# A change to a kernel

A Trainium2 kernel in raw Bass. Each change is traced through the code before it is run; then its result is given, and at the end why.

## The inputs

From the reference program:

~~~python
kernel_name = 'mk_conv_seq_d2_conv_nchw256_8c8d96'
~~~

The reference program's inputs, by name, type and shape:

~~~text
x: float32 [4, 256, 64, 64]
L0_conv_w1: float32 [128, 256, 7, 7]
L0_conv_b1: float32 [128]
L0_conv_w2: float32 [49, 128, 1, 1]
L0_conv_b2: float32 [49]
L1_conv_w1: float32 [64, 256, 1, 1]
L1_conv_g1: float32 [64]
L1_conv_b1: float32 [64]
L1_conv_w2: float32 [64, 64, 3, 3]
L1_conv_g2: float32 [64]
L1_conv_b2: float32 [64]
L1_conv_w3: float32 [256, 64, 1, 1]
L1_conv_g3: float32 [256]
L1_conv_b3: float32 [256]
~~~

## The kernel

This version passes the check below. Parts that the changes do not touch are left out, as marked.

~~~python
from contextlib import ExitStack
import numpy as np
import concourse.bass as bass
from concourse import mybir
F32 = mybir.dt.float32
F32R = mybir.dt.float32r
ALU = mybir.AluOpType
ACT = mybir.ActivationFunctionType
AX_X = mybir.AxisListType.X
P = 128
B, C, H, W = 4, 256, 64, 64
CB = C // P
K = 7
KK = K * K
KP = KK - 1
MID0 = 128
SH, SW = H // 2, W // 2
SPX = SH * SW
HALF = SPX // 2
HR = SH // 2
PAD = K // 2
NT = SH // 4
MID1 = 64
STEPS = 4 * B
EPS = 1e-5
PAIRS = 2 * B
XC = W + 2 * PAD + 2
XLEN = SH * XC + 6
NF = K * KP
BANK = 10 * KP
# ... lines 31 to 58 left out
LAG = 3
# ... lines 60 to 86 left out
def build(nc, x, w1, b1, w2, b2, v1, g1, c1, v2, g2, c2, v3, g3, c3, out):
# ... lines 88 to 91 left out
    with top:
        def sem(name):
            return top.enter_context(nc.semaphore(name))
        def sb(stack, name, shape, dt=F32):
            return stack.enter_context(nc.sbuf_tensor(name, shape, dt))
        ps = top.enter_context(nc.psum_tensor("ps", [P, 8, 512], F32))
        psR = [ps[:, 3, :], ps[:, 4, :]]
# ... lines 99 to 101 left out
        gavg = sb(top, "gavg", [P, P])
        stats1 = sb(top, "stats1", [MID1, 2 * STEPS, 6])
        bn = sb(top, "bn", [P, 8])
# ... lines 105 to 117 left out
        bias = sb(l0r, "bias", [P, BANK])
# ... lines 119 to 131 left out
        v1raw = sb(l0a, "v1raw", [MID1, C])
# ... lines 133 to 140 left out
        xT_hi = sb(l0b, "xT_hi", [P, XT_SLOTS, C], F32R)
        xT_lo = sb(l0b, "xT_lo", [P, XT_SLOTS, C], F32R)
        band_hi = sb(l0b, "band_hi", [P, 4, WIN, SW], F32R)
        band_lo = sb(l0b, "band_lo", [P, 4, WIN, SW], F32R)
        x1 = sb(l0b, "x1", [P, CB, HALF])
        x1_hi = sb(l0b, "x1_hi", [P, CB, HALF], F32R)
        x1_lo = sb(l0b, "x1_lo", [P, CB, HALF], F32R)
        y1 = sb(l0b, "y1", [MID1, 2, HALF])
# ... lines 149 to 152 left out
        raw = sb(l0b, "raw", [P, NT, PXB])
# ... lines 154 to 156 left out
        l1 = ExitStack()
        y = sb(l1, "y", [P, 8, SPX])
        v3_hi = sb(l1, "v3_hi", [P, 2, C], F32R)
        v3_lo = sb(l1, "v3_lo", [P, 2, C], F32R)
        stats = sb(l1, "stats", [P, 16, 6])
        sums = sb(l1, "sums", [P, 8])
        gm = sb(l1, "gm", [P, 16])
# ... lines 164 to 178 stand in the diff
        h1_hi = sb(h1s, "h1_hi", [P, B, 2, SH + 1, SW + 2], F32R)
        h1_lo = sb(h1s, "h1_lo", [P, B, 2, SH + 1, SW + 2], F32R)
        v3raw = sb(h1s, "v3raw", [P, CB, 2, MID1])
        vraw = ExitStack()
        v2raw = sb(vraw, "v2raw", [P, 2, MID1 * 9])
        vraw.close()
        vT = sb(h1s, "vT", [P, C])
        cov = sb(h1s, "cov", [P, P])
        quad = sb(h1s, "quad", [P, C])
# ... lines 188 to 193 stand in the diff
        x1in = sb(l1, "x1in", [P, 7, 4, SPX])
        hT = sb(l1, "hT", [P, 2, 4, 2 * P], F32R)
        l1.close()
        def x1_place(u):
            return y[:, 4:8, :] if u == 6 else x1in[:, (2, 3, 4, 5, 6, 1, None, 0)[u], :, :]
        def out_place(u):
            place = x1_place(u - 1) if u else y[:, 0:4, :]
            return place.rearrange("p i e -> p (i e)").rearrange("p (r c) -> p r c", c=W)
        zeroed, consts, masked = sem("zeroed"), sem("consts"), sem("masked")
        small_loaded, bn_loaded, w1_loaded = sem("small_loaded"), sem("bn_loaded"), [sem(f"w1_loaded{i}") for i in range(3)]
        w2_loaded = sem("w2_loaded")
        bands_zero, edge_done = sem("bands_zero"), sem("edge_done")
        prep_pe, prep_dve = sem("prep_pe"), sem("prep_dve")
        weff_done, whi_done, wf_done, wlo_done = sem("weff_done"), sem("whi_done"), sem("wf_done"), sem("wlo_done")
        v1_hi_done, v1_lo_done = sem("v1_hi_done"), sem("v1_lo_done")
        wmade, wsum_hi_done, wsum_lo_done = sem("wmade"), sem("wsum_hi_done"), sem("wsum_lo_done")
        stage_zero, product_done, staged = sem("stage_zero"), sem("product_done"), sem("staged")
        x_loaded = [sem(f"x_loaded{i}") for i in range(XBUFS)]
        pads_done, a_done, b_done, c_done = sem("pads_done"), sem("a_done"), sem("b_done"), sem("c_done")
        sig_dve, sig_pool, sig_step = sem("sig_dve"), sem("sig_pool"), sem("sig_step")
        sig_hi_done, sig_lo_done, chunk_done = sem("sig_hi_done"), sem("sig_lo_done"), sem("chunk_done")
        comb_done, spilled, add_done = sem("comb_done"), sem("spilled"), sem("add_done")
        max_done, sub_done, exp_done = sem("max_done"), sem("sub_done"), sem("exp_done")
        norm_done, probs_done = sem("norm_done"), sem("probs_done")
        scattered, raw_loaded = [sem("scattered0"), sem("scattered1")], [sem("raw_loaded0"), sem("raw_loaded1")]
        bt_done, band_hi_done, band_lo_done = sem("bt_done"), sem("band_hi_done"), sem("band_lo_done")
        xq_loaded = [sem("xq_loaded0"), sem("xq_loaded1")]
        raw2_loaded = sem("raw2_loaded")
        xq2_loaded = [sem(f"xq2_loaded{i}") for i in range(4)]
        xt_done, xT_hi_done, xT_lo_done = sem("xt_done"), sem("xT_hi_done"), sem("xT_lo_done")
        unit_done, x1_hi_done, x1_done, x1_lo_done = sem("unit_done"), sem("x1_hi_done"), sem("x1_done"), sem("x1_lo_done")
        y_done, yhalf_done, y1_done = sem("y_done"), sem("yhalf_done"), sem("y1_done")
        y1_stat = sem("y1_stat")
        x1_stored, y1_stored = [sem("x1_stored0"), sem("x1_stored1")], [sem("y1_stored0"), sem("y1_stored1")]
# ... lines 228 to 234 stand in the diff
        hT_ps, hT_hi_done, hT_lo_done, gram_done = sem("hT_ps"), sem("hT_hi_done"), sem("hT_lo_done"), sem("gram_done")
        quad_ps, sums_ps = sem("quad_ps"), sem("sums_ps")
        f_done, f_added, f_out = sem("f_done"), sem("f_added"), sem("f_out")
        x1_back = [sem(f"x1_back{u}") for u in range(8)]
        out_stored = sem("out_stored")
        block = top.enter_context(nc.Block())
        def schedule(q):
            conv = q // 2 if q < 2 * PAIRS else None
            first = SLOTS * q
            image = q - LAG if 0 <= q - LAG < STEPS else None
            tail = q - LAG - 1 if 0 <= q - LAG - 1 < STEPS else None
            coming = q - LAG + 1 if 0 <= q - LAG + 1 < STEPS else None
            soft = q // 2 - 1 if q % 2 == 0 and 0 <= q // 2 - 1 < PAIRS else None
            return conv, first, image, tail, coming, soft
        def image_parts(q, part):
            if q == LAG:
# ... lines 251 to 254 left out
        def positions(flat, off, step):
            return bass.AP(tensor=flat.tensor, offset=flat.offset + off,
                           ap=[list(flat.ap[0]), [step, 4 * JN], [4 * JN * step, 8], [1, 2]])
        def packed(flat):
            return flat.rearrange("p (m g b) -> p m g b", g=8, b=2)
        def every_fourth(flat, t):
            return flat[:, 2 * t:2 * t + 8 * SH * JN - 6].rearrange("p (m b) -> p m b", b=2)[:, ::4, :]
# ... lines 262 to 269 left out
        def last_unit(t):
            return max(i for i, (h, tt) in enumerate(UNITS) if tt == t)
# ... lines 272 to 299 left out
        def wait_xT(eng, g, pt):
# ... lines 301 to 307 left out
            if before >= 0:
                eng.wait_ge(unit_done, len(UNITS) * (before // NT) + last_unit(before % NT) + 1)
# ... lines 310 to 357 left out
        def turn_bank_at(kind, g, i):
            return turns[turn_of[kind, g, i]][3]
# ... lines 360 to 382 left out
        PIECES = [(0, 0, HR + 1), (1, 0, HR + 1), (0, HR + 1, SH), (1, HR + 1, SH)] + [(i, 0, SH) for i in range(2, 8)]
        def h1_part(h1, i, a, r0, r1):
            return h1[64 * a:64 * a + 64, i // 2, i % 2, a + r0:a + r1, 1:SW + 1]
        def y_part(i, a, r0, r1):
            return y[64 * a:64 * a + 64, i, r0 * SW:r1 * SW].rearrange("p (r c) -> p r c", c=SW)
# ... lines 388 to 420 left out
        def _(sp):
# ... lines 422 to 517 left out
            def half(q):
# ... lines 519 to 531 left out
                last = q == 2 * PAIRS - 1
# ... lines 533 to 574 left out
            for h in range(2):
                sp.wait_ge(x1_stored[h], 16 * STEPS)
# ... lines 577 to 579 left out
            sp.wait_ge(y1_stat, 2 * STEPS)
            for h in range(2):
                sp.wait_ge(y1_stored[h], 16 * STEPS // 2)
            for u in range(5):
                load_x1(u)
            sp.wait_ge(c2_done, 16)
# ... lines 586 to 590 left out
            sp.wait_ge(bn_dve, BN3_READ)
# ... lines 592 to 596 left out
        def _(pool):
# ... lines 598 to 607 left out
            pool.memset(bias[:, :], 0.0).then_inc(consts, 1)
# ... lines 609 to 617 left out
            def signal(k):
# ... lines 619 to 625 left out
                pool.tensor_tensor(whole[:, k % TBUFS, :].rearrange("p (m b) -> p m b", b=2), two[:, :, 1, :], two[:, :, 0, :],
                                   ALU.add if point == ONE else ALU.subtract).then_inc(sig_pool, 1)
# ... lines 628 to 631 left out
            def c_of(i):
                pool.wait_ge(b_done, i + 1)
                n = SH * XC // 2
                for j in range(2):
# ... lines 636 to 638 left out
                    pool.tensor_tensor(a, b, a, ALU.subtract).then_inc(c_done, 1)
# ... lines 640 to 664 left out
            for k in range(NCHUNK):
                slot(k)
            pool.wait_ge(chunk_done, NCHUNK)
            pool.wait_ge(sig_lo_done, NCHUNK)
            for t in (v2_hi, v2_lo, v3_hi, v3_lo):
                pool.memset(t[:, :, :].bitcast(F32), 0.0).then_inc(corners, 1)
            pool.wait_ge(corners, 4)
# ... lines 672 to 690 stand in the diff
            for i in range(8):
                pool.wait_ge(centered, 2 * i + 2)
                pool.tensor_tensor(h2_lo[:, i, :], y[:, i, :], h2_hi[:, i, :].bitcast(F32), ALU.subtract
                                   ).then_inc(h2_lo_done, 1)
        @block.scalar
        def _(act):
            def copy(dst, src):
                return act.activation(dst, src, ACT.Copy)
# ... lines 699 to 701 left out
            for kb in range(CB):
                copy(v1pack[:, kb, 0:MID1], psXT[:, kb * MID1:(kb + 1) * MID1]).then_inc(v1_hi_done, 1)
            act.wait_ge(consts, 11)
            def sig_hi(k):
# ... lines 706 to 708 left out
                copy(split(k, 0), positions(whole[:, k % TBUFS, :], 0, 2)).then_inc(sig_hi_done, 1)
            def whole_hi(i):
                cb, j = divmod(i, len(WHOLES))
                act.wait_ge(wmade, MADE[6] * cb + WHOLE_AT[j])
                copy(w_hi[:, cb, WHOLES[j], :], wsum[:, i % 3, :]).then_inc(wsum_hi_done, 1)
            def stage_copy(i):
# ... lines 715 to 717 left out
                copy(stage(i)[0:64 + KP, :], stage_ps(i)[0:64 + KP, :]).then_inc(staged, 1)
            def column(i):
                cb, v = divmod(i, K)
                act.wait_ge(weff_done, i + 1)
                if v in DIRECT:
                    copy(taps_of(w_hi[:, cb, DIRECT[v], :]), column_ps(i)).then_inc(whi_done, 1)
                if cb:
                    act.wait_ge(wmade, MADE[3] if v <= 3 else MADE[6])
                copy(taps_of(wf[:, v, :]), column_ps(i)).then_inc(wf_done, 1)
# ... lines 727 to 761 left out
            def x_hi(g, h):
# ... lines 763 to 765 left out
                for cb in range(CB):
                    copy(x1_of(g, h)[1][:, cb, :], psX(g, h)[cb]).then_inc(x1_hi_done, 1)
            def x_out(g, h):
                if g >= DRAIN:
                    act.wait_ge(x1_stored[h], 16 * g)
                elif h == 1 and g < DRAIN - 1:
                    act.wait_ge(x1_stored[0], 16 * (g + 1))
                elif h == 0 and g:
                    act.wait_ge(x1_stored[1], 16 * g)
                for cb in range(CB):
                    if late(g, h):
                        act.wait_ge(x1_lo_done, 4 * g + 2 * h + cb + 1)
                    copy(x1_of(g, h)[0][:, cb, :], psX(g, h)[cb]).then_inc(x1_done, 1)
                act.wait_ge(x1_done, 4 * g + 2 * h + 2)
                act.dma_start(x1_dram[g][:, :, h * HALF:(h + 1) * HALF].rearrange("b p e -> p b e"),
                              x1_of(g, h)[0][:, :, :]).then_inc(x1_stored[h], 16)
            def xT(g, pt):
                act.wait_ge(xt_done, x_count(g, pt))
                wait_xT(act, g, pt)
                copy(xT_pair(g, pt)[0], turn_bank("x", g, pt).rearrange("p (t c) -> p t c", c=C)).then_inc(xT_hi_done, 1)
            def bandhi(g, t):
                act.wait_ge(bt_done, NT * g + t + 1)
                wait_slot(act, g, t)
                lo, hi = band_cols(t)
                copy(by_fours(band_at(g, t)[0][:, band_rows(t), :]), window_of(turn_bank("band", g, t)[:, lo:hi])).then_inc(band_hi_done, 1)
            def yhalf(g, h):
                act.wait_ge(y_done, 2 * g + h + 1)
                if g > DRAIN:
                    act.wait_ge(y1_stored[g % 2], 16 * (g // 2))
                elif 0 < g < DRAIN:
                    act.wait_ge(y1_stored[(g - 1) % 2], 16 * ((g + 1) // 2))
                copy(y1_of(g)[:, h, :], turn_bank("proj", g, h)[MID1:P, :]).then_inc(yhalf_done, 1)
            def exponentials(s):
                act.wait_ge(sub_done, s + 1)
                act.activation(probs[:, :, :, 0], smx[:, 1, :].rearrange("p (w r) -> p w r", r=4), ACT.Exp, scale=-1.0).then_inc(exp_done, 1)
# ... lines 801 to 839 left out
            def half(q):
                conv, first, image, tail, coming, soft = schedule(q)
                for part in range(2 * SLOTS + 1):
                    if part == 0 and tail is not None:
                        x_hi(tail, 1)
                        x_out(tail, 1)
                    if part == 6 and tail is not None:
                        yhalf(tail, 1)
                    if image is not None:
                        for i in image_parts(q, part):
                            image_part(image, i)
                    if part == 6 and soft is not None:
                        exponentials(soft)
                    if part % 2 and conv is not None and 1 < first + part // 2 < NCHUNK - RING + 2:
# ... lines 854 to 869 left out
                between(g)
            def prepare(parts):
                act.wait_ge(corners, 4)
                act.wait_ge(vt_done, 2)
                for a in parts:
                    rows = slice(64 * a, 64 * a + 64)
# ... lines 876 to 907 stand in the diff
                copy(y[:, k // 2, (k % 2) * HALF:(k % 2 + 1) * HALF], ps[:, k % 8, :]).then_inc(c2_copied, 1)
            def hT_hi(k):
                act.wait_ge(hT_ps, k + 1)
# ... lines 911 to 917 stand in the diff
                    act.wait_ge(c2_copied, 16)
                act.activation(y[:, i, :], y[:, i, :], ACT.Relu, bias=shift[:, 1:2], scale=scale[:, 1:2],
                               accum_out=sums[:, i:i + 1]).then_inc(relu2, 1)
                if i:
                    for k in (2 * i - 2, 2 * i - 1):
# ... lines 923 to 929 stand in the diff
                if u == 0:
                    act.wait_ge(hT_ps, 16)
                    act.wait_ge(h2_lo_done, 8)
                else:
                    act.wait_ge(f_out, 4 * u)
                for k in range(4):
                    h, a = divmod(k, 2)
                    act.wait_ge(f_added, 4 * u + k + 1)
                    act.activation(out_place(u)[:, 32 * h + a:32 * h + 32:2, :].rearrange("p r (c b) -> p b r c", b=2),
                                   x1_place(u)[:, 2 * a:2 * a + 2, h * HALF:(h + 1) * HALF].rearrange("p b (r c) -> p b r c", c=SW),
                                   ACT.Relu, bias=shift[:, 2 + cb:3 + cb]).then_inc(f_out, 1)
        @block.tensor
        def _(pe):
            def mm3(dst, l_hi, l_lo, r_hi_, r_lo_, first, last, **kw):
                pe.matmul(dst, l_hi, r_hi_, start=first, stop=False, **kw)
                pe.matmul(dst, l_hi, r_lo_, start=False, stop=False, **kw)
                return pe.matmul(dst, l_lo, r_hi_, start=False, stop=last, **kw)
            def product(i, lo, hi):
# ... lines 948 to 950 left out
                for e in range(2):
                    to = stage_ps(i)[64 * e:64 * e + KP, P * e:4 * P].rearrange("p (t c) -> p t c", c=P)
                    mm = pe.matmul(to[:, :, lo:hi], w2T[:, :],
                                   w1raw[:, kb, lo:hi, v + K * e:KK:2 * K].rearrange("m c t -> m t c"), start=True, stop=True)
                return mm
            def turned(i):
# ... lines 957 to 961 left out
                for t in range(4):
                    n = 64 + KP if t else KP
                    mm = pe.transpose(psW[i % 4][:, P * (3 - t):P * (3 - t) + n], stage(i)[0:n, P * t:P * t + P], ident[0:n, 0:n])
                mm.then_inc(weff_done, 1)
# ... lines 966 to 974 left out
            for kb in range(CB):
                pe.transpose(psXT[:, kb * MID1:(kb + 1) * MID1], v1raw[:, kb * P:(kb + 1) * P],
                             ident[0:MID1, 0:MID1]).then_inc(prep_pe, 1)
# ... lines 978 to 998 left out
            def conv_part(k, part):
# ... lines 1000 to 1028 left out
                for q, rho in todo[:cut] if part == 0 else todo[cut:]:
# ... lines 1030 to 1032 left out
                    mm = mm3(ps[:, bank_of(s, point), KP * rho:KP * rho + NF], hi, lo, w_hi[:, cb, w, :], w_lo[:, cb, w, :],
                             (cb, q, rho) == (0, 0, 0), (cb, q, rho) == (CB - 1, len(taps) - 1, 3), skip_group_check=True)
                if part == 1:
                    mm.then_inc(chunk_done, 1)
            def band_T(g, t):
# ... lines 1038 to 1044 left out
                for i in range(3):
                    tile = t - 1 + i
                    if 0 <= tile < NT:
                        src = raw_of(g, tile)[:, (2 - i) * P:(3 - i) * P]
                        mm = pe.transpose(bank[:, i * P:(i + 1) * P], src, ident[:, :])
                mm.then_inc(bt_done, 1)
            def x_T(g, pt):
# ... lines 1052 to 1060 left out
                for t in range(2):
                    for kb in range(CB):
                        mm = pe.transpose(bank[:, t * C + kb * P:t * C + (kb + 1) * P],
                                          src[:, kb, 4 * t:4 * t + 4, g % 2::2], ident[:, :])
                mm.then_inc(xt_done, 1)
            def unit(g, i):
# ... lines 1067 to 1080 left out
                for cb in range(CB):
                    cols = slice(cb * P, (cb + 1) * P)
                    mm = mm3(psX(g, h)[cb][:, (lo - HR * h) * SW:(hi - HR * h) * SW],
# ... lines 1084 to 1086 left out
            def proj(g, h):
                bank = take_bank(pe, "proj", g, h)
                for cb in range(CB):
                    pe.wait_ge(x1_hi_done, 4 * g + 2 * h + cb + 1)
                    pe.wait_ge(x1_lo_done, 4 * g + 2 * h + cb + 1)
                    for j, r in enumerate(x1_of(g, h)[1:3]):
                        mm = pe.matmul(bank, v1pack[:, cb, :], r[:, cb, :],
# ... lines 1094 to 1189 left out
            def prepare():
                pe.wait_ge(v_loaded, 16 * 4)
                pe.wait_ge(x1_lo_done, 4 * STEPS - 2)
                pe.wait_ge(x1_done, 4 * STEPS - 2)
                for k in range(2):
                    for t in range(6 - 3 * k):
                        mm = pe.transpose(psR[k][:, t * MID1:(t + 1) * MID1], v2raw[0:MID1, :, 6 * k + t::9],
                                          ident[0:MID1, 0:MID1])
                    if k == 1:
                        for cb in range(CB):
                            mm = pe.transpose(psR[1][:, C + cb * P:C + (cb + 1) * P], v3raw[:, cb, :, :], ident[:, :])
                    mm.then_inc(vt_done, 1)
            for q in range(2 * PAIRS):
                half(q)
            for g in range(DRAIN, STEPS):
# ... lines 1205 to 1218 stand in the diff
            pe.wait_ge(vT_done, 2)
            pe.wait_ge(borders, 8)
            for k in C2_ORDER:
# ... lines 1222 to 1227 stand in the diff
                    if n1 == 0 and b == 0:
                        pe.wait_ge(h1_lo_done, 4 * h + 2 * (xb % 2) + 2)
                    elif k % 4 == 0:
                        pe.wait_ge(h1_lo_done, 4 * n1 + 2 * (xb % 2) + 6)
                    r0, c0 = HR * h + t // 3, 1 + xb // 2
                    src = n1, xb % 2, slice(r0, r0 + HR), slice(c0, c0 + SW)
                    mm = mm3(ps[:, k % 8, :], v2_hi[:, t, :], v2_lo[:, t, :],
                             h1_hi[:, src[0], src[1], src[2], src[3]], h1_lo[:, src[0], src[1], src[2], src[3]],
                             i == 0, i == 5)
                mm.then_inc(c2_done, 1)
            def warm(count):
# ... lines 1239 to 1248 stand in the diff
                if k >= 4:
                    pe.wait_ge(hT_lo_done, k - 3)
                for t in range(4):
                    at = h * HALF + t * P
                    mm = pe.transpose(hT_bank(k)[:, t * P:(t + 1) * P], y[:, i, at:at + P], ident[:, :])
                mm.then_inc(hT_ps, 1)
            def gram(k):
                pe.wait_ge(hT_hi_done, k + 1)
                pe.wait_ge(hT_lo_done, k + 1)
                for t in range(4):
                    mm = pe.matmul(ps[:, 2, 0:2 * P], hT[:, k % 2, t, 0:P], hT[:, k % 2, t, :], start=(k, t) == (0, 0), stop=(k, t) == (15, 3))
                mm.then_inc(gram_done, 1)
            for k in range(16):
                hT_of(k)
                if k >= 2:
# ... lines 1264 to 1294 stand in the diff
            def minus(dst, a, b):
                return dve.tensor_tensor(dst, a, b, ALU.subtract)
            for i in range(4):
                dve.memset(stage_ps(i), 0.0).then_inc(stage_zero, 1)
            dve.wait_ge(prep_pe, 1)
            dve.tensor_copy(edge[:, 6:7], psU[:, 0:1]).then_inc(edge_done, 1)
            dve.wait_ge(edge_done, 1)
            minus(w2T[:, :], psU[:, 1:KK], edge[:, 6:7].to_broadcast([P, KP])).then_inc(prep_dve, 1)
            dve.wait_ge(consts, 11)
            dve.wait_ge(small_loaded, 48)
            dve.tensor_copy(b1bc[:, :], b1s[:, 0:1].to_broadcast([P, P])).then_inc(prep_dve, 1)
            minus(b2row[:, :], b2raw[:, 1:KK], b2raw[:, 0:1].to_broadcast([1, KP])).then_inc(prep_dve, 1)
            for i, cols in enumerate((ident[:, 14::16], ident[:, 0::16], ident[:, 0:16], ident[:, P - 16:P],
                                      ident[:, 15::16], ident[:, 1::16])):
                dve.tensor_reduce(edge[:, i:i + 1], cols, AX_X, ALU.add).then_inc(edge_done, 1)
            dve.wait_ge(edge_done, 7)
            dve.tensor_tensor(edge[:, 0:2], edge[:, 0:2], edge[:, 4:6], ALU.add).then_inc(edge_done, 1)
            dve.wait_ge(edge_done, 8)
            dve.tensor_scalar(edge[:, 0:4], edge[:, 0:4], -1.0, 1.0, ALU.mult, ALU.add).then_inc(edge_done, 1)
            dve.wait_ge(edge_done, 9)
            for f in range(4):
                if f < PAD:
                    dve.tensor_copy(inside[:, f, 0:PAD - f], edge[:, 2:3].to_broadcast([P, PAD - f])).then_inc(edge_done, 1)
                if f:
                    dve.tensor_copy(inside[:, f, K - f:K], edge[:, 3:4].to_broadcast([P, f])).then_inc(edge_done, 1)
            dve.wait_ge(edge_done, 15)
            dve.wait_ge(v1_hi_done, 2)
            for kb in range(CB):
                minus(v1pack[:, kb, MID1:P], psXT[:, kb * MID1:(kb + 1) * MID1],
                      v1pack[:, kb, 0:MID1].bitcast(F32)).then_inc(v1_lo_done, 1)
            dve.wait_ge(prep_pe, 4)
            dve.tensor_copy(bias[:, 3 * KP:7 * KP].rearrange("p (r k) -> p r k", k=KP),
                            psB.unsqueeze(1).to_broadcast([P, 4, KP])).then_inc(prep_dve, 1)
            counted = [0]
            def filter_op(out, factor, a, b):
                if counted[0]:
                    dve.wait_ge(wmade, counted[0])
                dve.scalar_tensor_tensor(out=out, in0=a, scalar=factor, in1=b, op0=ALU.mult, op1=ALU.add).then_inc(wmade, 1)
                counted[0] += 1
            def direct_lo(cb, v):
# ... lines 1335 to 1337 left out
                minus(taps_of(w_lo[:, cb, w, :]), column_ps(i), taps_of(w_hi[:, cb, w, :]).bitcast(F32)).then_inc(wlo_done, 1)
            def filter_lo(i):
# ... lines 1340 to 1342 left out
                minus(w_lo[:, cb, w, :], wsum[:, i % 3, :], w_hi[:, cb, w, :].bitcast(F32)).then_inc(wsum_lo_done, 1)
# ... lines 1344 to 1362 left out
            def signal(k):
# ... lines 1364 to 1371 left out
                def make(factor, a, b, done):
                    dve.scalar_tensor_tensor(out=dst, in0=a, scalar=factor, in1=b, op0=ALU.mult, op1=ALU.add).then_inc(done, 1)
# ... lines 1374 to 1384 left out
            def a_of(i):
# ... lines 1386 to 1388 left out
                flat = xflat(i)
                dve.scalar_tensor_tensor(out=flat[:, 0:n], in0=flat[:, 0:n], scalar=-2.0, in1=flat[:, 2:n + 2],
                                         op0=ALU.mult, op1=ALU.add).then_inc(a_done, 1)
            def b_of(i):
# ... lines 1393 to 1396 left out
                dve.scalar_tensor_tensor(out=pairs2.rearrange("p (m c) -> p m c", c=4), in0=a, scalar=-0.25, in1=b,
                                         op0=ALU.mult, op1=ALU.add).then_inc(b_done, 1)
            def c_of(i):
                dve.wait_ge(b_done, i + 1)
                a, b = (xflat(i)[:, o:o + SH * XC] for o in (0, 4))
                minus(a, b, a).then_inc(c_done, 2)
# ... lines 1403 to 1484 left out
            def x_lo(g, h):
                for cb in range(CB):
# ... lines 1487 to 1489 left out
                    minus(x1_of(g, h)[2][:, cb, :], psX(g, h)[cb], x1_of(g, h)[1][:, cb, :].bitcast(F32)).then_inc(x1_lo_done, 1)
            def xT(g, pt):
# ... lines 1492 to 1494 left out
                minus(lo, turn_bank("x", g, pt).rearrange("p (t c) -> p t c", c=C), hi.bitcast(F32)).then_inc(xT_lo_done, 1)
            def bandlo(g, t):
                dve.wait_ge(band_hi_done, NT * g + t + 1)
# ... lines 1498 to 1502 left out
            def y_out(g, h):
                dve.wait_ge(yhalf_done, 2 * g + h + 1)
                dve.tensor_tensor(y1_of(g)[:, h, :], turn_bank("proj", g, h)[0:MID1, :], y1_of(g)[:, h, :], ALU.add).then_inc(y1_done, 1)
                dve.wait_ge(y1_done, 2 * g + h + 1)
                dve.bn_stats(stats1[:, 2 * g + h, :], y1_of(g)[:, h, :]).then_inc(y1_stat, 1)
# ... lines 1508 to 1537 left out
            def half(q):
# ... lines 1539 to 1545 left out
                for part in range(2 * SLOTS + 1):
# ... lines 1547 to 1559 left out
                    if part == 2 and tail is not None:
                        x_lo(tail, 1)
                    if conv is not None:
                        for i in combos.get(part, ()):
                            combine(conv, i)
                    if part == 4 and soft is not None:
                        softmax_top(soft)
                    if part == 7 and soft is not None:
                        softmax_end(soft)
                    if conv is not None and part < 2 * SLOTS:
# ... lines 1570 to 1583 left out
            def drain(g):
# ... lines 1585 to 1590 left out
                bandlo(g, 5)
                if g > DRAIN:
                    xT(g, 3)
                x_lo(g, 0)
                bandlo(g, 6)
                bandlo(g, 7)
                if g + 1 < STEPS:
# ... lines 1598 to 1604 stand in the diff
                    minus(lo, v2_of(rows, ty), hi.bitcast(F32)).then_inc(v_lo_done, 1)
                minus(v3_lo[rows, a, :], psR[1][rows, C:2 * C], v3_hi[rows, a, :].bitcast(F32)).then_inc(v_lo_done, 1)
            for q in range(2 * PAIRS):
# ... lines 1608 to 1668 stand in the diff
                dve.tensor_scalar(y[:, i, :], y[:, i, :], gm[:, 2:3], None, ALU.subtract).then_inc(centered, 1)
                dve.wait_ge(centered, 2 * i + 1)
                dve.tensor_copy(h2_hi[:, i, :], y[:, i, :]).then_inc(centered, 1)
                if i:
                    for k in (2 * i - 2, 2 * i - 1):
                        hT_lo(k)
            link(dve.tensor_reduce(gm[:, 3:4], sums[:, :], AX_X, ALU.add))
            link(dve.tensor_scalar(gm[:, 14:15], gm[:, 3:4], 2.0 / (B * H * W), gm[:, 2:3], ALU.mult, ALU.subtract))
            link(dve.tensor_scalar(gm[:, 0:2], gm[:, 14:15].to_broadcast([P, 2]), 0.5, None, ALU.mult))
            for k in (14, 15):
                hT_lo(k)
            dve.wait_ge(cov_zero, 1)
# ... lines 1681 to 1699 stand in the diff
                if m % 4 == 0:
                    dve.wait_ge(x1_back[u], 16)
                dve.wait_ge(f_done, m + 1)
# ... lines 1703 to 1711 stand in the diff
    import concourse.bacc as bacc
    from concourse.bass_utils import run_bass_kernel_spmd
    nc = bacc.Bacc("TRN2", target_bir_lowering=False, num_devices=1, dynamic_dma_scratch_size=1024)
    arrays, args = {}, []
    for name in _INS:
        a = np.ascontiguousarray(inputs[name])
        arrays[f"in_{name}"] = a
        args.append(nc.dram_tensor(f"in_{name}", a.shape, mybir.dt.from_np(a.dtype), kind="ExternalInput").ap())
    args.append(nc.dram_tensor("out_0", (B, C, H, W), F32, kind="ExternalOutput").ap())
# ... lines 1721 to 1723 left out
~~~

## The check

Each version is built for the chip and then run in the instruction-level simulator with its race detector on. The run must end, and the outputs must be finite and agree with the reference within bounds. A version can fail by a data race, a semaphore race, a deadlock, NaN or inf, wrong values, a read of memory that it has not written, or a refusal by the build. The simulator fills memory that was never written with NaN and refuses most reads of bytes that still belong to an earlier tile. The race detector takes semaphore waits and drains, with what follows from them, as order. Queue order serves between TensorE's matmuls and transposes, except in the row-tile case below; on another engine it does not order a compute instruction's write after an earlier compute instruction's read, whatever the distance. It also counts as data races, when nothing orders them, two engines on one PSUM bank and 32-partition quadrant, reads included; two matmuls from different row tiles of one tiling mode into one bank and quadrant; and two Pool instructions in which different Q7 cores both read or both write the same 16 partitions, the cores being counted from each operand's start partition. A wait on an engine's compute instruction covers its earlier compute instructions. Most reads of SBUF or PSUM bytes last written under another tensor's name are refused, padding included.

## Change 1, to the kernel above

~~~diff
--- before.py
+++ after.py
@@ -164,15 +164,16 @@
         mv = sb(l1, "mv", [P, 16])
         scale = sb(l1, "scale", [P, 4])
         shift = sb(l1, "shift", [P, 4])
+        eps = sb(l1, "eps", [P, 1])
         l0d = ExitStack()
         xq2 = sb(l0d, "xq2", [P, 4, CB, 8, W])
         xT2_hi = sb(l0d, "xT2_hi", [P, NT, C], F32R)
         xT2_lo = sb(l0d, "xT2_lo", [P, NT, C], F32R)
         band2_hi = sb(l0d, "band2_hi", [P, NT, WIN, SW], F32R)
         band2_lo = sb(l0d, "band2_lo", [P, NT, WIN, SW], F32R)
-        x1_2 = sb(l0d, "x1_2", [P, CB, HALF])
         x1_2_hi = sb(l0d, "x1_2_hi", [P, CB, HALF], F32R)
         x1_2_lo = sb(l0d, "x1_2_lo", [P, CB, HALF], F32R)
+        x1_2 = sb(l0d, "x1_2", [P, CB, HALF])
         y1_2 = sb(l0d, "y1_2", [MID1, 2, HALF])
         l0d.close()
         h1s = ExitStack()
@@ -188,6 +189,7 @@
         rest = sb(h1s, "rest", [P, 2 * MID1 * 9 - 2 * C - P])
         v2_hi = sb(h1s, "v2_hi", [P, 6, P], F32R)
         v2_lo = sb(h1s, "v2_lo", [P, 6, P], F32R)
+        z = sb(h1s, "z", [P, 2, SPX])
         h1s.close()
         h2_hi = sb(l1, "h2_hi", [P, 8, SPX], F32R)
         h2_lo = sb(l1, "h2_lo", [P, 8, SPX], F32R)
@@ -228,7 +230,7 @@
         v_loaded = sem("v_loaded")
         y_loaded, borders, corners, vt_done, v_hi_done, v_lo_done = sem("y_loaded"), sem("borders"), sem("corners"), sem("vt_done"), sem("v_hi_done"), sem("v_lo_done")
         bn_dve, bn_pe, bn_act = sem("bn_dve"), sem("bn_pe"), sem("bn_act")
-        relu1, h1_hi_done, h1_lo_done = sem("relu1"), sem("h1_hi_done"), sem("h1_lo_done")
+        eps_set, z_done, h1_hi_done, h1_lo_done = sem("eps_set"), sem("z_done"), sem("h1_hi_done"), sem("h1_lo_done")
         relu2, h2_lo_done = sem("relu2"), sem("h2_lo_done")
         c2_done, c2_copied, c2_stat = sem("c2_done"), sem("c2_copied"), sem("c2_stat")
         vT_done, center_done, cov_zero, centered = sem("vT_done"), sem("center_done"), sem("cov_zero"), sem("centered")
@@ -672,19 +674,19 @@
             pool.wait_ge(unit_done, len(UNITS) * STEPS)
             pool.wait_ge(y_done, 2 * STEPS)
             done = 0
-            for t in (h1_hi, h1_lo):
-                if t is h1_lo:
+            for t, n1 in ((h1_hi, slice(0, B)), (h1_lo, slice(0, B // 2)), (h1_lo, slice(B // 2, B))):
+                if done == 8:
                     pool.wait_ge(x1_stored[1], 16 * STEPS)
                     pool.wait_ge(y1_stored[1], 16 * STEPS // 2)
                     pool.wait_ge(y1_stat, 2 * STEPS)
                 for a, e in ((1, 0), (0, SH)):
                     if done:
                         pool.wait_ge(borders, done)
-                    pool.memset(t[64 * a:64 * a + 64, :, :, e, 1:SW + 1].bitcast(F32), 0.0).then_inc(borders, 1)
+                    pool.memset(t[64 * a:64 * a + 64, n1, :, e, 1:SW + 1].bitcast(F32), 0.0).then_inc(borders, 1)
                     done += 1
                 pool.wait_ge(borders, done)
                 for e in (0, SW + 1):
-                    pool.memset(t[:, :, :, :, e:e + 1].bitcast(F32), 0.0).then_inc(borders, 1)
+                    pool.memset(t[:, n1, :, :, e:e + 1].bitcast(F32), 0.0).then_inc(borders, 1)
                 done += 2
             pool.wait_ge(vt_done, 2)
             pool.memset(cov[:, :], 0.0).then_inc(cov_zero, 1)
@@ -876,32 +878,38 @@
                     for dst, ty in v2_blocks(v2_hi)[3 * a:3 * a + 3]:
                         copy(dst, v2_of(rows, ty)).then_inc(v_hi_done, 1)
                     copy(v3_hi[rows, a, :], psR[1][rows, C:2 * C]).then_inc(v_hi_done, 1)
-                    copy(vT[rows, :], psR[1][rows, C:2 * C]).then_inc(vT_done, 1)
+            def keep_vT(a):
+                rows = slice(64 * a, 64 * a + 64)
+                copy(vT[rows, :], psR[1][rows, C:2 * C]).then_inc(vT_done, 1)
             for q in range(2 * PAIRS):
                 half(q)
             for g in range(DRAIN, STEPS):
                 drain(g)
+            act.wait_ge(eps_set, 1)
+            act.activation(mv[:, 14:15], eps[:, :], ACT.Sqrt)
             x_hi(STEPS - 1, 1)
             prepare((0,))
+            keep_vT(0)
             yhalf(STEPS - 1, 1)
             x_out(STEPS - 1, 1)
             prepare((1,))
-            def root(i, k):
+            act.wait_ge(bn_pe, 1)
+            act.activation(mv[:, 8:10], ps[:, 7, 1:2].to_broadcast([P, 2]), ACT.Sqrt, bias=eps[:, :], scale=2.0).then_inc(bn_act, 1)
+            keep_vT(1)
+            def root(k, var):
                 act.wait_ge(bn_dve, k)
-                act.activation(mv[:, 8:10], mv[:, 6:8], ACT.Sqrt).then_inc(bn_act, 1)
-            root(1, BN1_ROOT)
-            act.wait_ge(bn_dve, BN1_END)
+                act.activation(mv[:, 8:10], var, ACT.Sqrt, bias=eps[:, :]).then_inc(bn_act, 1)
             act.wait_ge(y_loaded, 16 * (STEPS - LAG))
             act.wait_ge(unit_done, len(UNITS) * STEPS)
+            act.wait_ge(bn_dve, BN1_END)
             for n, (i, r0, r1) in enumerate(PIECES):
                 if i == 6:
                     for h in range(2):
                         act.wait_ge(y1_stored[h], 16 * STEPS // 2)
-                part = y[:, i, r0 * SW:r1 * SW]
-                act.activation(part, part, ACT.Relu, bias=shift[:, 0:1], scale=scale[:, 0:1]).then_inc(relu1, 1)
-                act.wait_ge(relu1, n + 1)
                 for a in range(2):
-                    copy(h1_part(h1_hi, i, a, r0, r1), y_part(i, a, r0, r1)).then_inc(h1_hi_done, 1)
+                    rows = slice(64 * a, 64 * a + 64)
+                    act.activation(h1_part(h1_hi, i, a, r0, r1), y_part(i, a, r0, r1), ACT.Relu,
+                                   bias=shift[rows, 0:1], scale=scale[rows, 0:1]).then_inc(h1_hi_done, 1)
             act.wait_ge(h1_lo_done, 2 * len(PIECES))
             for n, k in enumerate(C2_ORDER):
                 act.wait_ge(c2_done, n + 1)
@@ -911,7 +919,7 @@
                 if k >= 2:
                     act.wait_ge(gram_done, k - 1)
                 copy(hT[:, k % 2, :, 0:P], hT_bank(k).rearrange("p (t c) -> p t c", c=P)).then_inc(hT_hi_done, 1)
-            root(2, BN2_ROOT)
+            root(BN2_ROOT, mv[:, 5:6].to_broadcast([P, 2]))
             act.wait_ge(bn_dve, BN2_END)
             for i in range(8):
                 if i == 0:
@@ -923,7 +931,7 @@
                         hT_hi(k)
             for k in (14, 15):
                 hT_hi(k)
-            root(3, BN3_ROOT)
+            root(BN3_ROOT, gm[:, 12:14])
             act.wait_ge(bn_dve, BN3_END)
             for u in range(8):
                 cb = u % 2
@@ -1205,14 +1213,11 @@
                 drain(g)
             prepare()
             proj(STEPS - 1, 1)
-            def average(k, col):
-                pe.wait_ge(bn_dve, k)
-                pe.matmul(ps[:, 7, 0:1], gavg[:, :], mv[:, col:col + 1], start=True, stop=True).then_inc(bn_pe, 1)
             pe.wait_ge(bn_dve, BN1_STAT)
             pe.matmul(ps[:, 7, 0:2], gavg[0:MID1, :], mv[0:MID1, 0:2], start=True, stop=True).then_inc(bn_pe, 1)
             pe.wait_ge(band_lo_done, NT * STEPS)
             spare = [b for b in (turn_bank_at("band", STEPS - 1, t) for t in (NT - 1, NT - 2)) if b != 7][0]
-            for i in range(14):
+            for i in range(11):
                 pe.matmul(ps[:, spare, 0:P], ident[:, :], ident[:, :], start=True, stop=True)
             pe.wait_ge(v_lo_done, 8)
             pe.wait_ge(v_hi_done, 8)
@@ -1222,6 +1227,8 @@
                 n1, b, h = k // 4, (k // 2) % 2, k % 2
                 if k >= 8:
                     pe.wait_ge(c2_copied, C2_ORDER.index(k - 8) + 1)
+                if k == 8:
+                    pe.wait_ge(borders, 12)
                 taps = sorted(range(6), key=lambda t: (b + t % 3 - 1) % 2)
                 for i, t in enumerate(taps):
                     xb = b + t % 3 - 1
@@ -1239,10 +1246,11 @@
                 for i in range(count):
                     pe.matmul(ps[:, 3, :], v2_hi[:, 0, :], v2_hi[:, 0:4, :].rearrange("p t m -> p (t m)"), start=True, stop=True)
             pe.wait_ge(c2_copied, 12)
-            warm(10)
-            average(BN2_MEAN, 0)
-            average(BN2_VAR, 4)
-            warm(16)
+            warm(4)
+            pe.wait_ge(c2_copied, 16)
+            pe.wait_ge(bn_dve, BN2_MEAN)
+            pe.matmul(ps[:, 7, 0:2], gavg[:, :], mv[:, 0:2], start=True, stop=True).then_inc(bn_pe, 1)
+            warm(13)
             def hT_of(k):
                 i, h = divmod(k, 2)
                 pe.wait_ge(centered, 2 * i + 2)
@@ -1264,31 +1272,32 @@
                     gram(k - 2)
             gram(14)
             gram(15)
-            def last(m):
+            def last(m, images=(0, 1)):
                 u, h, a = m // 4, (m // 2) % 2, m % 2
                 n, cb = u // 2, u % 2
                 if m == 3:
                     pe.wait_ge(bn_dve, BN3_READ)
                 elif m >= 4:
                     pe.wait_ge(f_added, m - 3)
-                for b in range(2):
+                for b in images:
                     sub = 2 * n + b
                     pe.wait_ge(centered, 2 * sub + 2)
                     pe.wait_ge(h2_lo_done, sub + 1)
                     mm = mm3(f_banks(m)[:, b, :], v3_hi[:, a, cb * P:(cb + 1) * P], v3_lo[:, a, cb * P:(cb + 1) * P],
                              h2_hi[:, sub, h * HALF:(h + 1) * HALF], h2_lo[:, sub, h * HALF:(h + 1) * HALF], True, True)
-                mm.then_inc(f_done, 1)
-            last(0)
+                if b == 1:
+                    mm.then_inc(f_done, 1)
+            last(0, (0,))
             pe.wait_ge(bn_dve, BN3_COV)
             pe.wait_ge(vT_done, 2)
             pe.matmul(ps[:, 3, 0:C], cov[:, :], vT[:, :], start=True, stop=True).then_inc(quad_ps, 1)
-            last(1)
+            last(0, (1,))
             pe.wait_ge(bn_dve, BN3_QUAD)
             for cb in range(CB):
                 pe.matmul(ps[:, 3, C + 2 * cb:C + 2 * cb + 2], vT[:, cb * P:(cb + 1) * P], gm[:, 0:2], start=True, stop=True)
                 mm = pe.matmul(ps[:, 3, C + 4 + cb:C + 5 + cb], quad[:, cb * P:(cb + 1) * P], gm[:, 15:16], start=True, stop=True)
             mm.then_inc(sums_ps, 1)
-            for m in range(2, 32):
+            for m in range(1, 32):
                 last(m)
         @block.vector
         def _(dve):
@@ -1598,7 +1607,6 @@
                     between(g)
             def prepare(a):
                 dve.wait_ge(v_hi_done, 4 * a + 4)
-                dve.wait_ge(vT_done, a + 1)
                 rows = slice(64 * a, 64 * a + 64)
                 for k in range(3 * a, 3 * a + 3):
                     (lo, ty), (hi, _) = v2_blocks(v2_lo)[k], v2_blocks(v2_hi)[k]
@@ -1608,61 +1616,89 @@
                 half(q)
             for g in range(DRAIN, STEPS):
                 drain(g)
+            done = [0]
+            def mark(op):
+                done[0] += 1
+                op.then_inc(bn_dve, 1)
+            def link(op):
+                mark(op)
+                dve.wait_ge(bn_dve, done[0])
+            def fold(t, rows, n):
+                link(dve.bn_aggr(mv[rows, 0:2], t[:, 0:n, :].rearrange("p k e -> p (k e)")))
+                mark(dve.memset(t[:, n - 1, 3:4], float(n * HALF)))
+                mark(dve.tensor_copy(t[:, n - 1, 4:5], mv[rows, 0:1]))
+                mark(dve.tensor_scalar(t[:, n - 1, 5:6], mv[rows, 1:2], float(n * HALF), None, ALU.mult))
+            def total(t, rows, n):
+                dve.wait_ge(bn_dve, done[0])
+                link(dve.bn_aggr(mv[rows, 0:2], t[:, :, :].rearrange("p k e -> p (k e)")[:, 6 * n - 3:]))
+            dve.memset(eps[:, :], EPS).then_inc(eps_set, 1)
+            dve.wait_ge(y1_stat, 2 * STEPS - 2)
+            fold(stats1, slice(0, MID1), 2 * STEPS - 2)
             y_out(STEPS - 1, 0)
             x_lo(STEPS - 1, 1)
             y_out(STEPS - 1, 1)
-            done = [0]
-            def link(op):
-                done[0] += 1
-                op.then_inc(bn_dve, 1)
-                dve.wait_ge(bn_dve, done[0])
             def hT_lo(k):
                 dve.wait_ge(hT_hi_done, k + 1)
                 if k >= 2:
                     dve.wait_ge(gram_done, k - 1)
                 minus(hT[:, k % 2, :, P:2 * P], hT_bank(k).rearrange("p (t c) -> p t c", c=P), hT[:, k % 2, :, 0:P].bitcast(F32)
                       ).then_inc(hT_lo_done, 1)
-            def affine(i, width, var, mean, gamma, beta, roots):
-                link(dve.tensor_scalar(mv[:, 6:8], var, EPS, None, ALU.add))
+            def affine(i, width, minus_mean, gamma, beta, roots):
+                link(dve.tensor_tensor(mv[:, 12:12 + width], minus_mean, gamma, ALU.mult))
                 dve.wait_ge(bn_act, roots)
                 sc, sh = scale[:, i:i + width], shift[:, i:i + width]
                 link(dve.reciprocal(mv[:, 10:12], mv[:, 8:10]))
-                link(dve.tensor_tensor(sc, mv[:, 10:10 + width], gamma, ALU.mult))
-                link(dve.tensor_tensor(mv[:, 12:12 + width], mean, sc, ALU.mult))
-                link(dve.tensor_tensor(sh, beta, mv[:, 12:12 + width], ALU.subtract))
-            def norm(i, pes):
-                link(dve.bn_aggr(mv[:, 0:2], stats[:, :, :].rearrange("p k e -> p (k e)")))
-                dve.wait_ge(bn_pe, pes)
-                link(dve.tensor_copy(mv[:, 2:3], ps[:, 7, 0:1]))
-                link(dve.tensor_tensor(mv[:, 3:4], mv[:, 0:1], mv[:, 2:3], ALU.subtract))
-                link(dve.scalar_tensor_tensor(out=mv[:, 4:5], in0=mv[:, 3:4], scalar=mv[:, 3:4], in1=mv[:, 1:2],
-                                              op0=ALU.mult, op1=ALU.add))
-                dve.wait_ge(bn_pe, pes + 1)
-                link(dve.tensor_copy(mv[:, 5:6], ps[:, 7, 0:1]))
-                affine(i, 1, mv[:, 5:6].to_broadcast([P, 2]), mv[:, 2:3], bn[:, 2 * i:2 * i + 1],
-                       bn[:, 2 * i + 1:2 * i + 2], i + 1)
+                mark(dve.tensor_tensor(sc, mv[:, 10:10 + width], gamma, ALU.mult))
+                for j in range(width):
+                    mark(dve.scalar_tensor_tensor(out=sh[:, j:j + 1], in0=mv[:, 12 + j:13 + j], scalar=mv[:, 10 + j:11 + j],
+                                                  in1=beta[:, j:j + 1], op0=ALU.mult, op1=ALU.add))
+                dve.wait_ge(bn_dve, done[0])
             dve.wait_ge(y1_stat, 2 * STEPS)
-            link(dve.bn_aggr(mv[0:MID1, 0:2], stats1[:, :, :].rearrange("p k e -> p (k e)")))
+            total(stats1, slice(0, MID1), 2 * STEPS - 2)
             dve.wait_ge(bn_loaded, 16 * 12)
+            prepare(0)
+            dve.wait_ge(bn_pe, 1)
+            link(dve.tensor_scalar(mv[:, 2:3], ps[:, 7, 0:1], -2.0, None, ALU.mult))
+            affine(0, 1, mv[:, 2:3], bn[:, 0:1], bn[:, 1:2], 1)
+            dve.wait_ge(y_loaded, 16 * (STEPS - LAG))
+            for n, (i, r0, r1) in enumerate(PIECES):
+                if i == 4:
+                    for h in range(2):
+                        dve.wait_ge(x1_stored[h], 16 * STEPS)
+                if i == 6:
+                    for h in range(2):
+                        dve.wait_ge(y1_stored[h], 16 * STEPS // 2)
+                if n > 1:
+                    dve.wait_ge(h1_lo_done, 2 * n - 2)
+                flat = z[:, n % 2, 0:(r1 - r0) * SW]
+                dve.tensor_scalar(flat, y[:, i, r0 * SW:r1 * SW], scale[:, 0:1], shift[:, 0:1], ALU.mult, ALU.add).then_inc(z_done, 1)
+                if n == 0:
+                    prepare(1)
+                dve.wait_ge(z_done, n + 1)
+                for a in range(2):
+                    dve.wait_ge(h1_hi_done, 2 * n + a + 1)
+                    dve.scalar_tensor_tensor(out=h1_part(h1_lo, i, a, r0, r1),
+                                             in0=flat[64 * a:64 * a + 64, :].rearrange("p (r c) -> p r c", c=SW), scalar=0.0,
+                                             in1=h1_part(h1_hi, i, a, r0, r1).bitcast(F32), op0=ALU.max, op1=ALU.subtract
+                                             ).then_inc(h1_lo_done, 1)
             dve.tensor_scalar(gm[:, 2:3], bn[:, 3:4], 0.0, None, ALU.max).then_inc(center_done, 1)
             dve.memset(gm[:, 15:16], 1.0 / (B * H * W)).then_inc(center_done, 1)
-            prepare(0)
-            dve.wait_ge(bn_pe, 1)
-            link(dve.tensor_scalar(mv[:, 2:4], ps[:, 7, 0:2], 2.0, None, ALU.mult))
-            affine(0, 1, mv[:, 3:4].to_broadcast([P, 2]), mv[:, 2:3], bn[:, 0:1], bn[:, 1:2], 1)
-            prepare(1)
-            dve.wait_ge(x1_stored[0], 16 * STEPS)
-            dve.wait_ge(x1_stored[1], 16 * STEPS)
-            dve.wait_ge(y1_stored[1], 16 * STEPS // 2)
-            for n, (i, r0, r1) in enumerate(PIECES):
-                for a in range(2):
-                    dve.wait_ge(h1_hi_done, 2 * n + a + 1)
-                    minus(h1_part(h1_lo, i, a, r0, r1), y_part(i, a, r0, r1), h1_part(h1_hi, i, a, r0, r1).bitcast(F32)).then_inc(h1_lo_done, 1)
             for n, k in enumerate(C2_ORDER):
-                dve.wait_ge(c2_copied, n + 1)
-                dve.bn_stats(stats[:, k, :], y[:, k // 2, (k % 2) * HALF:(k % 2 + 1) * HALF]).then_inc(c2_stat, 1)
+                if k < 15:
+                    dve.wait_ge(c2_copied, n + 1)
+                    dve.bn_stats(stats[:, k, :], y[:, k // 2, (k % 2) * HALF:(k % 2 + 1) * HALF]).then_inc(c2_stat, 1)
+            dve.wait_ge(c2_stat, 15)
+            fold(stats, slice(0, P), 15)
+            dve.wait_ge(c2_done, 16)
+            dve.bn_stats(stats[:, 15, :], ps[:, 7, :]).then_inc(c2_stat, 1)
             dve.wait_ge(c2_stat, 16)
-            norm(1, 2)
+            total(stats, slice(0, P), 15)
+            dve.wait_ge(bn_pe, 2)
+            link(dve.tensor_tensor(mv[:, 3:4], mv[:, 0:1], ps[:, 7, 0:1], ALU.subtract))
+            link(dve.scalar_tensor_tensor(out=mv[:, 5:6], in0=mv[:, 3:4], scalar=mv[:, 3:4], in1=ps[:, 7, 1:2],
+                                          op0=ALU.mult, op1=ALU.add))
+            link(dve.tensor_scalar(mv[:, 2:3], ps[:, 7, 0:1], -1.0, None, ALU.mult))
+            affine(1, 1, mv[:, 2:3], bn[:, 2:3], bn[:, 3:4], 2)
             dve.wait_ge(center_done, 2)
             for i in range(8):
                 dve.wait_ge(relu2, i + 1)
@@ -1681,19 +1717,21 @@
             dve.wait_ge(gram_done, 16)
             for a in range(2):
                 rows = slice(64 * a, 64 * a + 64)
-                link(dve.tensor_copy(cov[rows, 64 * a:64 * a + 64], ps[rows, 2, 64 * a:64 * a + 64]))
+                mark(dve.tensor_copy(cov[rows, 64 * a:64 * a + 64], ps[rows, 2, 64 * a:64 * a + 64]))
+            dve.wait_ge(bn_dve, done[0])
             for a in range(2):
                 rows, cols = slice(64 * a, 64 * a + 64), slice(64 * a, 64 * a + 64)
                 part = cov[rows, cols]
-                link(dve.scalar_tensor_tensor(out=part, in0=ps[rows, 2, P + 64 * a:P + 64 * a + 64], scalar=2.0, in1=part,
+                mark(dve.scalar_tensor_tensor(out=part, in0=ps[rows, 2, P + 64 * a:P + 64 * a + 64], scalar=2.0, in1=part,
                                               op0=ALU.mult, op1=ALU.add))
             dve.wait_ge(quad_ps, 1)
             link(dve.tensor_tensor(quad[:, :], ps[:, 3, 0:C], vT[:, :], ALU.mult))
             dve.wait_ge(sums_ps, 1)
-            link(dve.tensor_copy(gm[:, 4:10], ps[:, 3, C:C + 6]))
+            link(dve.tensor_copy(gm[:, 4:8], ps[:, 3, C:C + 4]))
             link(dve.tensor_tensor(gm[:, 10:12], gm[:, 4:8:2], gm[:, 4:8:2], ALU.mult))
-            link(dve.tensor_tensor(gm[:, 12:14], gm[:, 8:10], gm[:, 10:12], ALU.subtract))
-            affine(2, 2, gm[:, 12:14], gm[:, 5:8:2], bn[:, 4:6], bn[:, 6:8], 3)
+            link(dve.tensor_tensor(gm[:, 12:14], ps[:, 3, C + 4:C + 6], gm[:, 10:12], ALU.subtract))
+            link(dve.tensor_scalar(gm[:, 8:10], gm[:, 5:8:2], -1.0, None, ALU.mult))
+            affine(2, 2, gm[:, 8:10], bn[:, 4:6], bn[:, 6:8], 3)
             for m in range(32):
                 u, h, a = m // 4, (m // 2) % 2, m % 2
                 cb = u % 2
@@ -1703,9 +1741,9 @@
                 part = x1_place(u)[:, 2 * a:2 * a + 2, h * HALF:(h + 1) * HALF]
                 dve.scalar_tensor_tensor(out=part, in0=f_banks(m), scalar=scale[:, 2 + cb:3 + cb], in1=part,
                                          op0=ALU.mult, op1=ALU.add).then_inc(f_added, 1)
-BN1_STAT, BN1_ROOT, BN1_END = 1, 3, 7
-BN2_MEAN, BN2_VAR, BN2_ROOT, BN2_END = 8, 11, 13, 17
-BN3_COV, BN3_QUAD, BN3_READ, BN3_ROOT, BN3_END = 24, 25, 26, 29, 33
+BN1_STAT, BN1_END = 5, 10
+BN2_MEAN, BN2_ROOT, BN2_END = 15, 17, 22
+BN3_COV, BN3_QUAD, BN3_ROOT, BN3_READ, BN3_END = 29, 30, 33, 33, 39
 _INS = ["x", "L0_conv_w1", "L0_conv_b1", "L0_conv_w2", "L0_conv_b2", "L1_conv_w1", "L1_conv_g1", "L1_conv_b1",
         "L1_conv_w2", "L1_conv_g2", "L1_conv_b2", "L1_conv_w3", "L1_conv_g3", "L1_conv_b3"]
 def kernel(**inputs):
~~~

### Trace

1. Hunks in order.
- `eps` [P,1] joins `l1` before `l0d` and `h1s`, shifting both equally.
- `x1_2` moves behind `x1_2_hi`/`x1_2_lo`.
- `z` [P,2,SPX] joins `h1s` after `v2_lo`.
- `relu1` goes; `eps_set`, `z_done` come.
- Pool: border memsets in three groups; store waits move to `done == 8`; `borders` ends at 12.
- ACT: `keep_vT` split off, dummy `Sqrt`, BN1 root read from `ps[:, 7, 1:2]`, Relu writes `h1_hi` directly.
- ACT roots take `mv[:, 5:6]`, `gm[:, 12:14]`.
- PE: `average` removed, `borders >= 12` at k == 8, one BN2 matmul into `ps[:, 7, 0:2]`, `last(0)` split.
- DVE: `prepare` drops `vT_done`; `mark/link/fold/total`; new `affine`; `z` loop; `bn_stats` of `ps[:, 7, :]`; BN3 reworked; new constants.

2. `bn_dve` count. `fold` 4, `total` 5 (BN1_STAT). Mean 6, `affine` width 1 adds 4: 10 (BN1_END). `fold` 14, `total` 15 (BN2_MEAN). Then 16, 17 (BN2_ROOT, `mv[:, 5:6]` written), 18, `affine` 22 (BN2_END). Three `gm` links 25, `cov` marks 27 and 29 (BN3_COV), `quad` 30, copy 31, square 32, subtract 33 (ROOT and READ, last read of bank 3), 34, `affine` width 2 adds 5: 39. All constants agree.

3. Bank 7 at BN1. ACT runs `act.wait_ge(bn_pe, 1)` and then `act.activation(mv[:, 8:10], ps[:, 7, 1:2].to_broadcast([P, 2]), ACT.Sqrt, ...).then_inc(bn_act, 1)`. DVE runs `dve.wait_ge(bn_pe, 1)` and then `dve.tensor_scalar(mv[:, 2:3], ps[:, 7, 0:1], -2.0, ...)`. Both read bank 7 on all 128 partitions. Does any wait put one read before the other?

4. DVE's waits before its read include `y1_stat` (its own), `bn_loaded`, `v_hi_done >= 4` in `prepare(0)`, `bn_pe >= 1`. `v_hi_done` reaches 4 in ACT's `prepare((0,))`, which ACT issues before `keep_vT(0)`, `yhalf`, `x_out`, `prepare((1,))` and the root. `yhalf_done` in `y_out(15, 1)` is also earlier than the root. DVE's `wait_ge(bn_act, roots)` sits inside `affine`, two instructions after the bank-7 read. So nothing orders ACT's read first.

5. ACT's waits before its read include `eps_set`, `corners`, `vt_done`, `y_done`, `x1_lo_done`, `x1_done`, `bn_pe >= 1`. `bn_pe` carries DVE's history up to `bn_dve >= 5` through PE's `wait_ge(bn_dve, BN1_STAT)`. DVE's bank-7 read is increment 6, and ACT's first wait covering it is `BN1_END` = 10, after the root. So nothing orders DVE's read first either. The old code had only DVE reading `ps[:, 7, 0:2]`, with ACT taking `mv[:, 6:8]` from SBUF behind `BN1_ROOT`. The Trainium skill, "PSUM — Partial Sum Buffer", states that a ScalarE read and a VectorE read of one bank and quadrant collide even on disjoint columns, and the check counts that pairing as a data race. Columns 0 and 1 being different does not help. This is an unordered pair in the printed lines, on every schedule.

6. The dropped `dve.wait_ge(vT_done, a + 1)`. ACT: `prepare((0,))` brings `v_hi_done` to 4, then `keep_vT(0)` reads `psR[1]` (bank 4) on partitions 0–63. DVE `prepare(0)` reads `psR[1][rows, C:2 * C]` on the same partitions. Is it ordered? DVE's `y_out(15, 1)` comes earlier and waits `yhalf_done >= 32`; ACT issues `yhalf(15, 1)` after `keep_vT(0)`, and a wait on an engine's compute instruction covers its earlier compute instructions. Closed by `dve.wait_ge(yhalf_done, 2 * g + h + 1)`.

7. For a = 1: `keep_vT(1)` follows the root and reads bank 4, partitions 64–127. DVE `prepare(1)` runs at n == 0 after waiting `bn_act >= 1`, which covers the root but not the copy after it, and `v_hi_done >= 8`, which is earlier still. ACT's copy has no wait on DVE beyond `bn_dve >= 5`. The `h1_hi_done` wait comes after `prepare(1)`. DVE's `minus(v3_lo[rows, a, :], psR[1][rows, C:2 * C], ...)` and ACT's `copy(vT[rows, :], psR[1][rows, C:2 * C])` are then a second unordered pair, bank 4, quadrants 2 and 3; `v2_of` is left out and may add reads.

8. `eps`. DVE's memset increments `eps_set`; ACT waits `eps_set >= 1` before its first read, and later reads follow on ACT. The dummy write to `mv[:, 14:15]` has no printed reader. A [P,1] bias pointer in SBUF is a legal ACT operand.

9. `fold`. `stats1[:, 29, 3:6]` is overwritten after a linked `bn_aggr` read, itself behind `y1_stat >= 30`. `total` waits `bn_dve >= 4` before overwriting `mv[rows, 0:2]`, which the marks read. It reads from element 6·30−3 = 177: the folded triple plus entries 30, 31, behind `y1_stat >= 32`. Count 30·512 with count-times-variance matches the code's own use; the Trainium skill does not say how `bn_stats` lays out its six values.

10. Overlay, in KiB per partition from the common base. `h1_hi` is 4·2·33·34·4 = 35904 B (0–35.1), `h1_lo` 35.1–70.1, its first half ending at 52.6. In `l0d`: `xq2` 16, `xT2` pair 16, then the bands, whose `WIN` is left out. The position of `x1_2`, `y1_2` and `z` relative to each other cannot be formed, so the early memsets of `h1_lo[:, 0:2]` and the unguarded first writes of `z` are not decided here.

11. Pool counts. Groups end at 4, 8, 12. PE's `borders >= 8` covers `h1_hi` and images 0–1 of `h1_lo`; k = 8 is image 2 and waits 12. `C2_ORDER` is left out; k ≥ 8 waits on the copy of k − 8.

12. `z` ring. Piece n writes slot n % 2 after `h1_lo_done >= 2n − 2`: n = 2 waits 2, both reads of piece 0; n = 9 waits 16, piece 7 done. Sizes: 17·32 = 544 up to 32·32 = 1024 = SPX, in bounds. ACT no longer writes `y`, so both engines only read it. max(z, 0) − hi is the residual of the Relu.

13. Bank 7 at BN2. `bn_stats(stats[:, 15, :], ps[:, 7, :])` waits `c2_done >= 16` only, while ACT copies `ps[:, 15 % 8, :]` after its own `c2_done` wait. DVE's last `c2_copied` wait is the largest n + 1 with k < 15. If k = 15 is last in `C2_ORDER`, that is 15 and the two reads of bank 7 are a third unordered pair; the order list is left out. PE's BN2 matmul is closed by `c2_copied >= 16` and `bn_dve >= 15`.

14. BN3. `last(0, (0,))` ends with b = 0 and does not increment; `last(0, (1,))` does, so `f_done` still totals 32. `last(3)` waits `BN3_READ` = 33. Shift is −mean·gamma·rstd + beta, the same algebra as before.

15. Weighing. The first fault met is steps 3–5: ACT and DVE read bank 7 after the same `bn_pe >= 1` with no order, certain from printed waits. Step 7 follows closely and is equally unordered; step 13 is later and conditional; step 10 is undecided. The forecast is a data race by PSUM bank conflict.

Verdict before the run: it fails with a data race (chance of passing: 10 in 100).

### Result

The version failed with a data race.

~~~text
PsumBankConflict: PSUM bank conflict (core 0): Activation READ(ps) and the earlier DVE READ(ps) both use PSUM bank 7, partitions 0-31, and nothing orders them: the earlier instruction is DVE instruction #760 and engine Activation is only synchronized with DVE instructions through #755.
Prior Instruction I-11293 : DVE TensorScalarPtr wait:S[bn_pe]>=1 out=[dt.float32@mv_set+2:[[16, 128], [1, 1]]] in=[dt.float32@ps_set+3584:[[4096, 128], [1, 1]], -2] op0=AluOpType.mult reverse0=False op1=AluOpType.bypass reverse1=False apply_transpose=False is_tensor_scalar_addr=False is_scalar_tensor_tensor=False is_tensor_tensor_scan=False negate_second_output=False  update:S[bn_dve]++1
Current Instruction I-2617 : ACT Activation wait:S[bn_pe]>=1 out=[dt.float32@mv_set+8:[[16, 128], [1, 2]]] in=[dt.float32@ps_set+3585:[[4096, 128], [0, 2]], dt.float32@eps_set:[[1, 128], [1, 1]], 2, 0] func=ActivationFunctionType.Sqrt  update:S[bn_act]++1
~~~

## Trying a fix

Steps 3–5 found it: DVE #760 is the `-2.0` read, beyond Activation's coverage through #755; both sit behind `bn_pe>=1` on bank 7. Steps 7 and 13 name sibling pairs. DVE must wait for `bn_act`, `vT_done` and `c2_copied`; the last is likely needed, `C2_ORDER` being unprinted.

~~~diff
--- before.py
+++ after.py
@@ -1608,4 +1608,5 @@
             def prepare(a):
                 dve.wait_ge(v_hi_done, 4 * a + 4)
+                dve.wait_ge(vT_done, a + 1)
                 rows = slice(64 * a, 64 * a + 64)
                 for k in range(3 * a, 3 * a + 3):
@@ -1659,4 +1660,5 @@
             prepare(0)
             dve.wait_ge(bn_pe, 1)
+            dve.wait_ge(bn_act, 1)
             link(dve.tensor_scalar(mv[:, 2:3], ps[:, 7, 0:1], -2.0, None, ALU.mult))
             affine(0, 1, mv[:, 2:3], bn[:, 0:1], bn[:, 1:2], 1)
@@ -1690,5 +1692,5 @@
             dve.wait_ge(c2_stat, 15)
             fold(stats, slice(0, P), 15)
-            dve.wait_ge(c2_done, 16)
+            dve.wait_ge(c2_copied, 16)
             dve.bn_stats(stats[:, 15, :], ps[:, 7, :]).then_inc(c2_stat, 1)
             dve.wait_ge(c2_stat, 16)
~~~

The root on ACT needs no DVE step after the new `bn_act` wait, and `keep_vT(1)` follows it freely, so no cycle arises. All three PSUM read pairs become ordered, ACT first. No increment moves, so the `bn_dve` constants and the space total stand. `c2_copied` at 16 implies `c2_done` at 16. The open risk is the overlay of `z` and of `h1_lo` on left-out buffers, along with the folded statistics; passing remains more likely than not. Chance of passing: 77 in 100.

The patched version passed the check.

The run confirms that the check passes with all three waits; no hunk ran alone, and the patched version was not run on a chip. The patch cures the fault, giving up the overlap of each pair. For a = 0 `vT_done` adds order already given (step 6). "DVE must wait" is too strong: for bank 7, ACT could wait for DVE's read instead. The `c2_copied` hunk guesses at the left-out `C2_ORDER`.

## Why change 1 failed

A shared wait on the producing matmul orders each reader after the write, not the readers among themselves. The Trainium skill, "PSUM — Partial Sum Buffer", gives the rule: two engines that access one bank and quadrant at the same time collide, reads and disjoint columns included. Before the change DVE alone read these columns, and ACT took `mv[:, 6:8]` from SBUF behind `BN1_ROOT`.

On a chip, overlapping reads would raise `PSUM_COLLISION` and can return wrong data, by that page; whether these two short reads overlap is not run.

The trace in hindsight. Steps 3 to 5 decided it and hold. Step 12 names the wrong smallest piece: the two pieces with rows HR + 1 to SH hold 15·32 = 480 elements, less than its 544; its upper bound of 1024 stands.

Step 7's bank-4 pair follows from printed lines, though the message does not report it. Step 13's pair was not reported either and stays conditional on the left-out `C2_ORDER`. The patched version orders both. Step 9 rested on a `bn_stats` layout inferred from the code's own use, step 10 on the left-out `WIN`; the patched version passes with `fold`, the `z` buffer and the memsets untouched, which speaks for that layout and for the overlay that step 10 left undecided, in the check only.

To carry over. When a change makes a second engine access a PSUM bank that another engine accesses, reads included, check that one access is ordered after the other, or that they use different banks or different 32-partition quadrants; a shared wait on the matmul's semaphore does not order the two readers against each other.
